# Two graph-network layers with layer norm, then a top-two mixture of experts

A Trainium2 kernel in raw Bass, and a series of changes to it. Each change is traced through the code, then its result is given.

The kernel normalizes node rows, then runs two rounds of neighbour summing plus a two-matrix MLP, and finally a gated mixture of eight experts. Edges, taken in order of destination, are cut into chunks of 128, and a chunk becomes one item for each destination tile that it meets. GpSimd gathers each item's source rows into one of nine `ring` slots, TensorE multiplies them by a one-hot matrix, and VectorE adds the sum into the destination tile of `acc1` or `acc2`. The MLP and expert stages walk `GROUPS` groups of five tiles: TensorE fills the banks, ScalarE applies the activations, and VectorE scales, adds and normalizes. Several buffers share bytes, such as `hb`, `x2` and `xn2` inside `ring`, and `xnT` inside `acc1`. Each engine runs its own stream, and counting semaphores with explicit thresholds order all of them and the DMAs.

## The inputs

The reference program's inputs, by name, type and shape:

~~~text
x: float32 [3125, 256]
src: int32 [53125]
dst: int32 [53125]
L0_gnn_W1a: float32 [256, 512]
L0_gnn_b1a: float32 [512]
L0_gnn_W1b: float32 [512, 512]
L0_gnn_b1b: float32 [512]
L0_gnn_W2a: float32 [512, 512]
L0_gnn_b2a: float32 [512]
L0_gnn_W2b: float32 [512, 256]
L0_gnn_b2b: float32 [256]
L0_gnn_eps1: float32 []
L0_gnn_eps2: float32 []
L0_ffn_Wg: float32 [256, 8]
L0_ffn_bg: float32 [8]
L0_ffn_W1: float32 [8, 256, 512]
L0_ffn_b1: float32 [8, 512]
L0_ffn_W2: float32 [8, 512, 256]
L0_ffn_b2: float32 [8, 256]
~~~

## The kernel

This version passes the check below.

~~~python
from contextlib import ExitStack
import concourse.bass as bass
from concourse import mybir
F32 = mybir.dt.float32
I32 = mybir.dt.int32
ALU = mybir.AluOpType
ACT = mybir.ActivationFunctionType
AX_X = mybir.AxisListType.X
ds = bass.ds
P = 128
LN_EPS = 1e-5
U = 9
AGB = 3
GT = 5
def gnn_moe_kernel(nc, x, src, dst, W1a, b1a, W1b, b1b, W2a, b2a, W2b, b2b, eps1, eps2,
                   Wg, bg, W1, b1, W2, b2, out):
    N, D = x.shape
    H = W1a.shape[1]
    E = Wg.shape[1]
    EDGES = src.shape[0]
    TILES = -(-N // P)
    FULL = N // P
    TAIL = N - FULL * P
    NP = TILES * P
    CHUNKS = -(-EDGES // P)
    EFULL = EDGES // P
    ETAIL = EDGES - EFULL * P
    ITEMS = CHUNKS + TILES
    TURNS = ITEMS // U
    GROUPS = TILES // GT
    GN = GT * P
    HALF = GN // 2
    KD, KH = D // P, H // P
    BLK = 4
    EP = next(p for p in range(P, 0, -1) if EDGES % p == 0)
    EC = EDGES // EP
    assert ITEMS == TURNS * U and TILES == GROUPS * GT and ITEMS + U <= BLK * P and U % AGB == 0
    assert H == 512 and D == 256 and E == 8 and ETAIL > 0 and TAIL > 0 and EFULL == CHUNKS - 1
    with ExitStack() as ctx:
        def sb(name, shape, dt=F32):
            return ctx.enter_context(nc.sbuf_tensor(name, shape, dt))
        def sem(name):
            return ctx.enter_context(nc.semaphore(name))
        xn_d = nc.dram_tensor("xn_d", [NP, D], F32).ap()
        h_d = nc.dram_tensor("h_d", [NP, H], F32).ap()
        edges_d = nc.dram_tensor("edges_d", [CHUNKS + 1, 2 * P], I32).ap()
        item_tile_d = nc.dram_tensor("item_tile_d", [BLK * P], I32).ap()
        xs = sb("xs", [P, TILES, D])
        acc1 = sb("acc1", [P, TILES, D])
        acc2 = sb("acc2", [P, TILES, H])
        ring = sb("ring", [P, U, H])
        xnT = acc1[:, :, :].rearrange("p t d -> p (t d)").rearrange("p (k n) -> p k n", k=KD)
        tmp = acc2[:, :, :].rearrange("p t d -> p (t d)")
        dst_i = tmp[0:EP, 0:EC].bitcast(I32)
        dst_f = tmp[0:EP, EC:2 * EC]
        below = [tmp[0:EP, (t + 1) * EC:(t + 2) * EC] for t in range(TILES)]
        early = ring[:, :, :].rearrange("p u d -> p (u d)")
        item_edges_i = early[:, 0:BLK * 2 * P].bitcast(I32).rearrange("p (b c) -> p b c", b=BLK)
        item_edges_f = early[:, BLK * 2 * P:2 * BLK * 2 * P].rearrange("p (b c) -> p b c", b=BLK)
        w1a = sb("w1a", [P, KD, H])
        w1b = sb("w1b", [P, KH, H])
        w2a = sb("w2a", [P, KH, H])
        w2b = sb("w2b", [P, KH, D])
        wg = sb("wg", [P, KD, E])
        b1a_c = sb("b1a_c", [P, KH])
        b2a_c = sb("b2a_c", [P, KH])
        b1_c = sb("b1_c", [P, E, KH])
        b1b_r = sb("b1b_r", [1, H])
        b2b_r = sb("b2b_r", [1, D])
        bg_r = sb("bg_r", [1, E])
        b2_e = sb("b2_e", [E, D])
        scale1 = sb("scale1", [P, 1])
        scale2 = sb("scale2", [P, 1])
        we1 = sb("we1", [P, 2, KD, H])
        we2 = sb("we2", [P, 2, KH, D])
        ident = sb("ident", [P, P])
        ones = sb("ones", [P, P])
        node_id = sb("node_id", [P, P])
        item_id = sb("item_id", [P, BLK])
        expert_id = sb("expert_id", [P, E])
        pad_rows = sb("pad_rows", [2, 2 * P], I32)
        cnt = sb("cnt", [P, TILES])
        bound = sb("bound", [P, TILES + 1])
        bound_i = sb("bound_i", [P, 2, TILES + 1], I32)
        chunk_lo = sb("chunk_lo", [P, 2, TILES])
        per_tile = sb("per_tile", [P, 6, TILES])
        item_cmp = sb("item_cmp", [P, 2, BLK, TILES - 1])
        item_sum = sb("item_sum", [P, 6, BLK])
        item_chunk_i = sb("item_chunk_i", [P, BLK], I32)
        item_tile_i = sb("item_tile_i", [P, BLK], I32)
        item_tile_r = sb("item_tile_r", [1, BLK * P], I32)
        src_col = sb("src_col", [P, BLK * P], I32)
        dst_col = sb("dst_col", [P, BLK * P])
        idx = sb("idx", [P, U], I32)
        onehot = sb("onehot", [P, U, P])
        stats = sb("stats", [P, TILES, 6])
        mv = sb("mv", [P, TILES, 2])
        ln = sb("ln", [P, 5, TILES])
        stage = sb("stage", [P, 2, H])
        aT = sb("aT", [P, KH, GN])
        hT = sb("hT", [P, KH, GN])
        hb = ring[:, 0:GT, :]
        x2 = ring[:, :, :].rearrange("p u d -> p (u d)")[:, 0:GT * D].rearrange("p (t d) -> p t d", t=GT)
        xn2 = ring[:, :, :].rearrange("p u d -> p (u d)")[:, GT * D:2 * GT * D].rearrange("p (t d) -> p t d", t=GT)
        gates = sb("gates", [P, GT, E])
        top = sb("top", [P, GT, E])
        top_i = sb("top_i", [P, GT, E], mybir.dt.uint32)
        top_f = sb("top_f", [P, GT, E])
        pick = sb("pick", [P, GT, E])
        mask_g = sb("mask_g", [P, GT, E])
        maskT = sb("maskT", [E, GT, P])
        mask = sb("mask", [P, TILES, E])
        bank = [ctx.enter_context(nc.psum_tensor(f"bank{i}", [P, 512], F32)) for i in range(8)]
        s = {}
        def S(name):
            if name not in s:
                s[name] = sem(name)
            return s[name]
        x_in, edges_in, pad_made, pad_put, dst_in = S("x_in"), S("edges_in"), S("pad_made"), S("pad_put"), S("dst_in")
        consts, weights_in, prep, cnt_sum = S("consts"), S("weights_in"), S("prep"), S("cnt_sum")
        chunk_ids, items_in, items_T, tiles_out, tiles_in = (
            S("chunk_ids"), S("items_in"), S("items_T"), S("tiles_out"), S("tiles_in"))
        cols_made, tile_made = S("cols_made"), S("tile_made")
        stats_made, var_made, root_made, rstd_made, xn_made, xn_put, acc1_scaled = (
            S("stats_made"), S("var_made"), S("root_made"), S("rstd_made"), S("xn_made"), S("xn_put"), S("acc1_scaled"))
        gathered = [[S(f"gathered{L}_{u}") for u in range(U)] for L in range(2)]
        idx_ready = [S(f"idx_ready{L}") for L in range(2)]
        onehot_ready = [S(f"onehot_ready{L}") for L in range(2)]
        item_summed = [S(f"item_summed{L}") for L in range(2)]
        item_added = [S(f"item_added{L}") for L in range(2)]
        staged = [S(f"staged{L}") for L in range(2)]
        turned = [S(f"turned{L}") for L in range(2)]
        turned_out = [S(f"turned_out{L}") for L in range(2)]
        up = [S(f"up{L}") for L in range(3)]
        up_out = [S(f"up_out{L}") for L in range(3)]
        down = [S(f"down{L}") for L in range(3)]
        down_out = [S(f"down_out{L}") for L in range(2)]
        h_made, h_scaled = S("h_made"), S("h_scaled")
        h_put = [S(f"h_put{j}") for j in range(GT)]
        x2_stats, x2_var, x2_root, x2_rstd, xn2_made = S("x2_stats"), S("x2_var"), S("x2_root"), S("x2_rstd"), S("xn2_made")
        xn2_turned, xn2_out, gate_sum, gate_out = S("xn2_turned"), S("xn2_out"), S("gate_sum"), S("gate_out")
        topped, masked, mask_turned, mask_T, bias2, moe_added, x2_kept = (
            S("topped"), S("masked"), S("mask_turned"), S("mask_T"), S("bias2"), S("moe_added"), S("x2_kept"))
        xnT_kept = S("xnT_kept")
        expert_in = [S(f"expert_in{i}") for i in range(2)]
        out_put = S("out_put")
        dve = S("dve")
        block = ctx.enter_context(nc.Block())
        @block.sync
        def _(sp):
            tail_rows = x[FULL * P:N, :]
            sp.dma_start(dst_i, dst.rearrange("(p c) -> p c", p=EP)).then_inc(dst_in, 16)
            sp.wait_ge(pad_made, 3)
            sp.dma_start(edges_d[CHUNKS - 1:CHUNKS + 1, :], pad_rows[:, :]).then_inc(pad_put, 16)
            sp.dma_start(xs[:, 0:FULL, :], x[0:FULL * P, :].rearrange("(t p) d -> p t d", p=P)).then_inc(x_in, 16)
            sp.dma_start(xs[0:TAIL, FULL, :], tail_rows).then_inc(x_in, 16)
            for c, a in enumerate((src, dst)):
                sp.dma_start(edges_d[0:EFULL, c * P:c * P + P],
                             a[0:EFULL * P].rearrange("(c e) -> c e", e=P)).then_inc(edges_in, 16)
            sp.wait_ge(pad_put, 16)
            for c, a in enumerate((src, dst)):
                sp.dma_start(edges_d[EFULL:EFULL + 1, c * P:c * P + ETAIL],
                             a[EFULL * P:EDGES].rearrange("(c e) -> c e", c=1)).then_inc(edges_in, 16)
            with nc.allow_non_contiguous_dma(reason="biases as columns, one scalar for all partitions"):
                loads = [
                    (scale1[:, :], eps1.rearrange("(a b) -> a b", a=1).to_broadcast([P, 1])),
                    (scale2[:, :], eps2.rearrange("(a b) -> a b", a=1).to_broadcast([P, 1])),
                    (w1a[:, :, :], W1a.rearrange("(k p) n -> p k n", p=P)),
                    (w1b[:, :, :], W1b.rearrange("(k p) n -> p k n", p=P)),
                    (w2a[:, :, :], W2a.rearrange("(k p) n -> p k n", p=P)),
                    (w2b[:, :, :], W2b.rearrange("(k p) n -> p k n", p=P)),
                    (wg[:, :, :], Wg.rearrange("(k p) n -> p k n", p=P)),
                    (b1a_c[:, :], b1a.rearrange("(k p) -> p k", p=P)),
                    (b2a_c[:, :], b2a.rearrange("(k p) -> p k", p=P)),
                    (b1_c[:, :, :], b1.rearrange("e (k p) -> p e k", p=P)),
                    (b1b_r[:, :], b1b.rearrange("(a n) -> a n", a=1)),
                    (b2b_r[:, :], b2b.rearrange("(a n) -> a n", a=1)),
                    (bg_r[:, :], bg.rearrange("(a n) -> a n", a=1)),
                    (b2_e[:, :], b2),
                ]
                for to, of in loads:
                    sp.dma_start(to, of).then_inc(weights_in, 16)
                sp.wait_ge(tile_made, 1)
                sp.dma_start(item_tile_d.rearrange("(b p) -> p b", p=P), item_tile_i[:, :]).then_inc(tiles_out, 16)
            sp.wait_ge(tiles_out, 16)
            sp.dma_start(item_tile_r[:, :], item_tile_d.rearrange("(a n) -> a n", a=1)).then_inc(tiles_in, 16)
            sp.wait_ge(xn_made, TILES)
            sp.dma_start(xn_d.rearrange("(t p) d -> p t d", p=P), acc1[:, :, :]).then_inc(xn_put, 16)
            with sp.Fori(0, GROUPS) as g:
                for j in range(GT):
                    sp.wait_ge(h_made, g * GT + (j + 1))
                    sp.dma_start(h_d.rearrange("(t p) d -> t p d", p=P)[ds(g * GT + j, 1), :, :].rearrange("t p d -> (t p) d"),
                                 hb[:, j, :]).then_inc(h_put[j], 16)
            def load_expert(e, b):
                sp.dma_start(we1[:, b, :, :], W1[ds(e, 1), :, :].rearrange("e (k p) n -> p (e k) n", p=P)).then_inc(expert_in[b], 16)
                sp.dma_start(we2[:, b, :, :], W2[ds(e, 1), :, :].rearrange("e (k p) n -> p (e k) n", p=P)).then_inc(expert_in[b], 16)
            load_expert(0, 0)
            load_expert(1, 1)
            with sp.Fori(1, E // 2) as q:
                for b in range(2):
                    sp.wait_ge(down[2], q * (2 * TILES) + (b - 1) * TILES)
                    load_expert(q * 2 + b, b)
            sp.wait_ge(moe_added, (E + 1) * TILES)
            sp.dma_start(out[0:FULL * P, :].rearrange("(t p) d -> p t d", p=P), xs[:, 0:FULL, :]).then_inc(out_put, 16)
            sp.dma_start(out[FULL * P:N, :], xs[0:TAIL, FULL, :]).then_inc(out_put, 16)
            sp.wait_ge(out_put, 32)
            sp.wait_ge(weights_in, 16 * 14)
        @block.gpsimd
        def _(pool):
            pool.memset(pad_rows[:, 0:P], 0).then_inc(pad_made, 1)
            pool.memset(pad_rows[:, P:2 * P], -1).then_inc(pad_made, 1)
            pool.memset(xs[:, FULL, :], 0.0).then_inc(pad_made, 1)
            pool.memset(ident[:, :], 0.0).then_inc(consts, 1)
            pool.memset(ones[:, :], 1.0).then_inc(consts, 1)
            for t, n in ((node_id, P), (expert_id, E)):
                pool.iota(t[:, :], [[1, n]], base=0, channel_multiplier=0,
                          allow_small_or_imprecise_dtypes=True).then_inc(consts, 1)
            pool.iota(item_id[:, :], [[P, BLK]], base=0, channel_multiplier=1,
                      allow_small_or_imprecise_dtypes=True).then_inc(consts, 1)
            pool.wait_ge(consts, 5)
            pool.affine_select(out=ident[:, :], in_=ident[:, :], compare_op=ALU.not_equal, fill=1.0,
                               base=0, pattern=[[-1, P]], channel_multiplier=1).then_inc(consts, 1)
            pool.wait_ge(edges_in, 64)
            pool.wait_ge(pad_put, 16)
            pool.wait_ge(chunk_ids, 1)
            for b in range(BLK):
                pool.indirect_dma_start(item_edges_i[:, b, :], None, edges_d[:, :],
                                        bass.IndirectOffsetOnAxis(item_chunk_i[:, b:b + 1], 0)).then_inc(items_in, 16)
            def gathers(L, i0):
                table, W = ((xn_d, D), (h_d, H))[L]
                for u in range(U):
                    pool.wait_ge(idx_ready[L], i0 + (u + 1))
                    pool.nop(nofuse=True)
                    pool.indirect_dma_start(ring[:, u, 0:W], None, table[:, :],
                                            bass.IndirectOffsetOnAxis(idx[:, u:u + 1], 0)).then_inc(gathered[L][u], 16)
            def stage_tiles(L):
                acc, W = ((acc1, D), (acc2, H))[L]
                if L == 0:
                    pool.wait_ge(item_added[0], ITEMS)
                else:
                    pool.wait_ge(item_added[1], ITEMS)
                for j in range(2):
                    pool.tensor_copy(stage[:, j, 0:W], acc[:, j, :]).then_inc(staged[L], 1)
                with pool.Fori(2, TILES - 1, 2) as t:
                    for j in range(2):
                        pool.wait_ge(turned[L], t + (j - 1))
                        pool.tensor_copy(stage[:, j, 0:W], acc[:, ds(t + j, 1), :].rearrange("p t d -> p (t d)")).then_inc(staged[L], 1)
                pool.wait_ge(turned[L], TILES - 2)
                pool.tensor_copy(stage[:, 0, 0:W], acc[:, TILES - 1, :]).then_inc(staged[L], 1)
            pool.wait_ge(xn_put, 16)
            with pool.Fori(0, TURNS) as n:
                gathers(0, n * U)
            stage_tiles(0)
            for j in range(GT):
                pool.wait_ge(h_put[j], 16 * GROUPS)
            pool.wait_ge(down_out[0], TILES)
            with pool.Fori(0, TURNS) as n:
                gathers(1, n * U)
            stage_tiles(1)
        @block.scalar
        def _(act):
            act.wait_ge(var_made, 1)
            act.activation(ln[:, 1, :], ln[:, 0, :], ACT.Sqrt).then_inc(root_made, 1)
            def ids(L, i0, first):
                for u in range(U):
                    if not first:
                        act.wait_ge(item_summed[L], i0 + (u + 1 - U))
                    i = i0 + u
                    act.copy(idx[:, u:u + 1], src_col[:, ds(i, 1)]).then_inc(idx_ready[L], 1)
            def all_ids(L):
                ids(L, 0, True)
                with act.Fori(1, TURNS) as n:
                    ids(L, n * U, False)
            def mlp(L, g):
                K = (KD, KH)[L]
                bias = (b1a_c, b2a_c)[L]
                for j in range(GT):
                    act.wait_ge(turned[L], g * GT + (j + 1))
                    act.copy(aT[:, 0:K, j * P:j * P + P],
                             bank[j % 2][:, 0:K * P].rearrange("p (k n) -> p k n", k=K)).then_inc(turned_out[L], 1)
                for u in range(2 * KH):
                    m, half = u // 2, u % 2
                    act.wait_ge(up[L], g * (2 * KH) + (u + 1))
                    act.activation(hT[:, m, half * HALF:half * HALF + HALF], bank[2 + u % 4][:, 0:HALF], ACT.Relu,
                                   bias=bias[:, m:m + 1]).then_inc(up_out[L], 1)
            act.wait_ge(cols_made, 2)
            all_ids(0)
            act.wait_ge(weights_in, 16 * 14)
            def hidden(g, first):
                mlp(0, g)
                for j in range(GT):
                    act.wait_ge(down[0], g * GT + (j + 1))
                    if not first:
                        act.wait_ge(h_put[j], g * 16)
                        act.wait_ge(down_out[0], g * GT)
                    act.activation(hb[:, j, :], bank[6 + j % 2][:, :], ACT.Relu).then_inc(h_made, 1)
            hidden(0, True)
            with act.Fori(1, GROUPS) as g:
                hidden(g, False)
            all_ids(1)
            with act.Fori(0, GROUPS) as g:
                mlp(1, g)
                act.wait_ge(x2_var, g + 1)
                act.activation(ln[:, 1, 0:GT], ln[:, 0, 0:GT], ACT.Sqrt).then_inc(x2_root, 1)
                for j in range(GT):
                    act.wait_ge(xn2_turned, g * GT + (j + 1))
                    act.copy(aT[:, 0:KD, j * P:j * P + P],
                             bank[j % 2][:, 0:KD * P].rearrange("p (k n) -> p k n", k=KD)).then_inc(xn2_out, 1)
                act.wait_ge(xn2_out, g * GT + GT)
                act.copy(xnT[:, :, ds(g * GN, GN)], aT[:, 0:KD, :]).then_inc(xnT_kept, 1)
                for j in range(GT):
                    act.wait_ge(mask_turned, g * GT + (j + 1))
                    act.copy(maskT[:, j, :], bank[j % 2][0:E, 0:P]).then_inc(mask_T, 1)
            with act.Fori(0, E // 2) as q:
                for b in range(2):
                    with act.Fori(0, GROUPS) as g:
                        for u in range(2 * KH):
                            m, half = u // 2, u % 2
                            act.wait_ge(up[2], q * (4 * GROUPS * KH) + g * (2 * KH) + (b * 2 * GROUPS * KH + u + 1))
                            act.nop(nofuse=True)
                            act.activation(hT[:, m, half * HALF:half * HALF + HALF], bank[2 + u % 4][:, 0:HALF], ACT.Gelu,
                                           bias=b1_c[:, ds(q * 2 + b, 1), m:m + 1].rearrange("p e k -> p (e k)")).then_inc(up_out[2], 1)
        @block.tensor
        def _(pe):
            pe.wait_ge(consts, 6)
            pe.wait_ge(prep, 1)
            pe.matmul(bank[0][:, 0:TILES - 1], ones[0:EP, :], cnt[0:EP, 0:TILES - 1], start=True, stop=True).then_inc(cnt_sum, 1)
            pe.wait_ge(prep, 2)
            for b in range(BLK):
                for c in range(2):
                    pe.transpose(bank[1 + c][:, b * P:b * P + P], item_edges_f[:, b, c * P:c * P + P],
                                 ident[:, :]).then_inc(items_T, 1)
            def sums(L, n, first):
                W = (D, H)[L]
                for u in range(U):
                    i1 = n * U + (u + 1)
                    pe.wait_ge(gathered[L][u], n * 16 + 16)
                    pe.wait_ge(onehot_ready[L], i1)
                    if not (first and u < AGB):
                        pe.wait_ge(item_added[L], i1 - AGB)
                    pe.matmul(bank[3 + u % AGB][:, 0:W], onehot[:, u, :], ring[:, u, 0:W],
                              start=True, stop=True).then_inc(item_summed[L], 1)
            def all_sums(L):
                sums(L, 0, True)
                with pe.Fori(1, TURNS) as n:
                    sums(L, n, False)
            def mlp(L, g):
                K = (KD, KH)[L]
                w = (w1a, w2a)[L]
                wd = (w1b, w2b)[L]
                row = (b1b_r, b2b_r)[L]
                W = (H, D)[L]
                for j in range(GT):
                    pe.wait_ge(staged[L], g * GT + (j + 1))
                    if j >= 2:
                        pe.wait_ge(turned_out[L], g * GT + (j - 1))
                    for k in range(K):
                        mm = pe.transpose(bank[j % 2][:, k * P:k * P + P], stages[L](g, j)[:, k * P:k * P + P], ident[:, :])
                    mm.then_inc(turned[L], 1)
                pe.wait_ge(turned_out[L], g * GT + GT)
                for u in range(2 * KH):
                    m, half = u // 2, u % 2
                    if u >= 4:
                        pe.wait_ge(up_out[L], g * (2 * KH) + (u - 3))
                    for k in range(K):
                        mm = pe.matmul(bank[2 + u % 4][:, 0:HALF], w[:, k, m * P:m * P + P],
                                       aT[:, k, half * HALF:half * HALF + HALF], start=(k == 0), stop=(k == K - 1))
                    mm.then_inc(up[L], 1)
                pe.wait_ge(up_out[L], g * (2 * KH) + 2 * KH)
                for j in range(GT):
                    if j >= 2:
                        pe.wait_ge(down_out[L], g * GT + (j - 1))
                        if L == 0:
                            pe.wait_ge(h_made, g * GT + (j - 1))
                    for k in range(KH):
                        pe.matmul(bank[6 + j % 2][:, 0:W], hT[:, k, j * P:j * P + P], wd[:, k, :],
                                  start=(k == 0), stop=False)
                    pe.matmul(bank[6 + j % 2][:, 0:W], ones[0:1, :], row[:, :], start=False, stop=True).then_inc(down[L], 1)
                pe.wait_ge(down_out[L], g * GT + GT)
                if L == 0:
                    pe.wait_ge(h_made, g * GT + GT)
            stages = [lambda g, j: stage[:, 0, :], lambda g, j: stage[:, 0, :]]
            all_sums(0)
            pe.wait_ge(weights_in, 16 * 14)
            def grp(L, g, par):
                stages[L] = lambda g, j: stage[:, (j + par) % 2, :]
                mlp(L, g)
                if L == 1:
                    gate(g)
            def gate(g):
                pe.wait_ge(xn2_made, g + 1)
                for j in range(GT):
                    if j >= 2:
                        pe.wait_ge(xn2_out, g * GT + (j - 1))
                    for k in range(KD):
                        mm = pe.transpose(bank[j % 2][:, k * P:k * P + P], xn2[:, j, k * P:k * P + P], ident[:, :])
                    mm.then_inc(xn2_turned, 1)
                pe.wait_ge(xn2_out, g * GT + GT)
                for j in range(GT):
                    for k in range(KD):
                        pe.matmul(bank[2][:, j * E:j * E + E], aT[:, k, j * P:j * P + P], wg[:, k, :],
                                  start=(k == 0), stop=False)
                    mm = pe.matmul(bank[2][:, j * E:j * E + E], ones[0:1, :], bg_r[:, :], start=False, stop=True)
                mm.then_inc(gate_sum, 1)
                pe.wait_ge(masked, g + 1)
                for j in range(GT):
                    if j >= 2:
                        pe.wait_ge(mask_T, g * GT + (j - 1))
                    pe.transpose(bank[j % 2][0:E, 0:P], mask_g[:, j, :], ident[:, :]).then_inc(mask_turned, 1)
                for j in range(GT):
                    pe.wait_ge(mask_T, g * GT + (j + 1))
                    if j >= 2:
                        pe.wait_ge(moe_added, g * GT + (j - 1))
                    pe.matmul(bank[6 + j % 2][:, 0:D], maskT[:, j, :], b2_e[:, :], start=True, stop=True).then_inc(bias2, 1)
                pe.wait_ge(moe_added, g * GT + GT)
                pe.wait_ge(xnT_kept, g + 1)
            for L in range(2):
                if L == 1:
                    all_sums(1)
                with pe.Fori(0, GROUPS - 1, 2) as g:
                    grp(L, g, 0)
                    grp(L, g + 1, 1)
                grp(L, GROUPS - 1, 0)
            with pe.Fori(0, E // 2) as q:
                for b in range(2):
                    pe.wait_ge(expert_in[b], q * 32 + 32)
                    pe.nop(nofuse=True)
                    with pe.Fori(0, GROUPS) as g:
                        base = q * (4 * GROUPS * KH) + g * (2 * KH) + b * 2 * GROUPS * KH
                        for u in range(2 * KH):
                            m, half = u // 2, u % 2
                            if u >= 4:
                                pe.wait_ge(up_out[2], base + (u - 3))
                            for k in range(KD):
                                mm = pe.matmul(bank[2 + u % 4][:, 0:HALF], we1[:, b, k, m * P:m * P + P],
                                               xnT[:, k, ds(g * GN + half * HALF, HALF)], start=(k == 0), stop=(k == KD - 1))
                            mm.then_inc(up[2], 1)
                        pe.wait_ge(up_out[2], base + 2 * KH)
                        base = q * (2 * TILES) + g * GT + b * TILES
                        for j in range(GT):
                            if j >= 2:
                                pe.wait_ge(moe_added, base + (TILES + j - 1))
                            for k in range(KH):
                                mm = pe.matmul(bank[6 + j % 2][:, 0:D], hT[:, k, j * P:j * P + P], we2[:, b, k, :],
                                               start=(k == 0), stop=(k == KH - 1))
                            mm.then_inc(down[2], 1)
                        pe.wait_ge(moe_added, base + (TILES + GT))
        @block.vector
        def _(v):
            made = [0]
            def then(ins):
                made[0] += 1
                ins.then_inc(dve, 1)
                v.wait_ge(dve, made[0])
            v.wait_ge(dst_in, 16)
            then(v.tensor_copy(dst_f, dst_i))
            for t in range(1, TILES):
                ins = v.tensor_scalar(below[t], dst_f, float(t * P), None, ALU.is_lt, ALU.add, accum_out=cnt[0:EP, t - 1:t])
            ins.then_inc(prep, 1)
            v.memset(bound[:, 0:1], 0.0)
            v.memset(bound[:, TILES:TILES + 1], float(EDGES))
            v.wait_ge(cnt_sum, 1)
            then(v.tensor_copy(bound[:, 1:TILES], bank[0][:, 0:TILES - 1]))
            v.tensor_copy(bound_i[:, 0, :], bound[:, :])
            then(v.tensor_scalar(bound_i[:, 1, :], bound[:, :], float(P - 1), None, ALU.add))
            then(v.tensor_scalar(bound_i[:, :, :], bound_i[:, :, :], 7, None, ALU.arith_shift_right))
            v.tensor_copy(chunk_lo[:, 0, :], bound_i[:, 0, 0:TILES])
            then(v.tensor_copy(chunk_lo[:, 1, :], bound_i[:, 1, 1:TILES + 1]))
            n_, end_, start_, off_, step_ = (per_tile[:, k, :] for k in range(5))
            then(v.tensor_tensor(n_, chunk_lo[:, 1, :], chunk_lo[:, 0, :], ALU.subtract))
            then(v.tensor_tensor_scan(end_, n_, n_, 0.0, ALU.add, ALU.bypass))
            then(v.tensor_tensor(start_, end_, n_, ALU.subtract))
            then(v.tensor_tensor(off_, chunk_lo[:, 0, :], start_, ALU.subtract))
            then(v.tensor_tensor(step_[:, 1:TILES], off_[:, 1:TILES], off_[:, 0:TILES - 1], ALU.subtract))
            v.wait_ge(consts, 6)
            for b in range(BLK):
                v.tensor_scalar(item_cmp[:, 0, b, :], start_[:, 1:TILES], item_id[:, b:b + 1], None, ALU.is_le)
                ins = v.scalar_tensor_tensor(out=item_cmp[:, 1, b, :], in0=start_[:, 1:TILES], scalar=item_id[:, b:b + 1],
                                             in1=step_[:, 1:TILES], op0=ALU.is_le, op1=ALU.mult)
            then(ins)
            tile_, jump_, past_, chunk_, first_ = (item_sum[:, k, :] for k in range(5))
            v.tensor_reduce(tile_, item_cmp[:, 0, :, :], AX_X, ALU.add)
            v.tensor_reduce(jump_, item_cmp[:, 1, :, :], AX_X, ALU.add)
            then(v.tensor_scalar(past_, item_id[:, :], end_[:, TILES - 1:TILES], float(2 * CHUNKS), ALU.is_ge, ALU.mult))
            v.tensor_copy(item_tile_i[:, :], tile_).then_inc(tile_made, 1)
            then(v.tensor_tensor(chunk_, item_id[:, :], jump_, ALU.add))
            then(v.tensor_tensor(chunk_, chunk_, past_, ALU.add))
            v.tensor_scalar(item_chunk_i[:, :], chunk_, float(CHUNKS), None, ALU.min).then_inc(chunk_ids, 1)
            then(v.tensor_scalar(first_, tile_, float(P), None, ALU.mult))
            v.wait_ge(x_in, 32)
            with v.Fori(0, TILES) as t:
                v.bn_stats(stats[:, ds(t, 1), :].rearrange("p t d -> p (t d)"),
                           xs[:, ds(t, 1), :].rearrange("p t d -> p (t d)")).then_inc(stats_made, 1)
            v.wait_ge(stats_made, TILES)
            def rstd_of(n, roots, roots_value, made_sem, link):
                veps, root, rec, quo, rstd = (ln[:, k, 0:n] for k in range(5))
                mean, half_gap = mv[:, 0:n, 0], mv[:, 0:n, 1]
                st = [stats[:, 0:n, k] for k in range(6)]
                v.tensor_tensor(mean, st[1], st[4], ALU.add)
                v.tensor_tensor(half_gap, st[1], st[4], ALU.subtract)
                link(v.tensor_tensor(veps, st[2], st[5], ALU.add))
                v.tensor_scalar(mean, mean, 0.5, None, ALU.mult)
                link(v.tensor_scalar(half_gap, half_gap, 0.5, None, ALU.mult))
                v.tensor_scalar(veps, veps, 1.0 / D, LN_EPS, ALU.mult, ALU.add)
                link(v.tensor_tensor(half_gap, half_gap, half_gap, ALU.mult))
                v.tensor_tensor(veps, veps, half_gap, ALU.add).then_inc(made_sem, 1)
                v.wait_ge(roots, roots_value)
                link(v.reciprocal(rec, root))
                link(v.tensor_tensor(quo, veps, rec, ALU.mult))
                link(v.tensor_tensor(quo, quo, root, ALU.add))
                link(v.tensor_scalar(quo, quo, 0.5, None, ALU.mult))
                link(v.reciprocal(rstd, quo))
            rstd_of(TILES, root_made, 1, var_made, then)
            with v.Fori(0, TILES) as t:
                v.tensor_scalar(acc1[:, ds(t, 1), :].rearrange("p t d -> p (t d)"),
                                xs[:, ds(t, 1), :].rearrange("p t d -> p (t d)"),
                                mv[:, ds(t, 1), 0:1].rearrange("p t d -> p (t d)"), ln[:, 4, ds(t, 1)],
                                ALU.subtract, ALU.mult).then_inc(xn_made, 1)
            v.wait_ge(items_in, 16 * BLK)
            v.tensor_copy(item_edges_f[:, :, 0:P], item_edges_i[:, :, 0:P])
            for b in range(BLK):
                ins = v.tensor_scalar(item_edges_f[:, b, P:2 * P], item_edges_i[:, b, P:2 * P], first_[:, b:b + 1], None,
                                      ALU.subtract)
            ins.then_inc(prep, 1)
            v.wait_ge(items_T, 2 * BLK)
            v.tensor_copy(src_col[:, :], bank[1][:, :]).then_inc(cols_made, 1)
            v.tensor_copy(dst_col[:, :], bank[2][:, :]).then_inc(cols_made, 1)
            v.wait_ge(weights_in, 16 * 14)
            v.tensor_scalar(scale1[:, :], scale1[:, :], 1.0, None, ALU.add)
            then(v.tensor_scalar(scale2[:, :], scale2[:, :], 1.0, None, ALU.add))
            v.wait_ge(xn_made, TILES)
            v.wait_ge(xn_put, 16)
            then(v.tensor_scalar(acc1[:, :, :], acc1[:, :, :], scale1[:, :], None, ALU.mult))
            v.wait_ge(cols_made, 2)
            v.wait_ge(tiles_in, 16)
            def one_hot(L, i, u):
                v.tensor_scalar(onehot[:, u, :], node_id[:, :], dst_col[:, ds(i, 1)], None,
                                ALU.is_equal).then_inc(onehot_ready[L], 1)
            def add_items(L):
                acc, W = ((acc1, D), (acc2, H))[L]
                for u in range(U):
                    one_hot(L, u, u)
                with v.Fori(0, TURNS) as n:
                    for u in range(U):
                        i = n * U + u
                        t = v.value_load(item_tile_r[0:1, ds(i, 1)], min_val=0, max_val=TILES - 1)
                        at = acc[:, ds(t, 1), :].rearrange("p t d -> p (t d)")
                        v.wait_ge(onehot_ready[L], i + U)
                        v.wait_ge(item_summed[L], i + 1)
                        v.tensor_tensor(at, at, bank[3 + u % AGB][:, 0:W], ALU.add).then_inc(item_added[L], 1)
                        one_hot(L, i + U, u)
            add_items(0)
            with v.Fori(0, GROUPS) as g:
                for j in range(GT):
                    v.wait_ge(h_made, g * GT + (j + 1))
                    v.tensor_scalar(acc2[:, ds(g * GT + j, 1), :].rearrange("p t d -> p (t d)"), hb[:, j, :],
                                    scale2[:, :], None, ALU.mult).then_inc(down_out[0], 1)
            v.wait_ge(down_out[0], TILES)
            add_items(1)
            LINKS = 3 + 5 + 4
            with v.Fori(0, GROUPS) as g:
                for j in range(GT):
                    v.wait_ge(down[1], g * GT + (j + 1))
                    v.tensor_tensor(x2[:, j, :], xs[:, ds(g * GT + j, 1), :].rearrange("p t d -> p (t d)"),
                                    bank[6 + j % 2][:, 0:D], ALU.add).then_inc(down_out[1], 1)
                    v.wait_ge(down_out[1], g * GT + (j + 1))
                    v.bn_stats(stats[:, j, :], x2[:, j, :]).then_inc(x2_stats, 1)
                v.wait_ge(x2_stats, g * GT + GT)
                steps = [0]
                def link(ins):
                    steps[0] += 1
                    ins.then_inc(x2_rstd, 1)
                    v.wait_ge(x2_rstd, g * LINKS + steps[0])
                rstd_of(GT, x2_root, g + 1, x2_var, link)
                for j in range(GT):
                    ins = v.tensor_scalar(xn2[:, j, :], x2[:, j, :], mv[:, j, 0:1], ln[:, 4, j:j + 1],
                                          ALU.subtract, ALU.mult)
                ins.then_inc(xn2_made, 1)
                v.wait_ge(gate_sum, g + 1)
                link(v.tensor_copy(gates[:, :, :], bank[2][:, 0:GT * E].rearrange("p (t e) -> p t e", e=E)))
                v.nop(nofuse=True)
                for j in range(GT):
                    ins = v.max(top[:, j, :], gates[:, j, :])
                link(ins)
                v.nop(nofuse=True)
                for j in range(GT):
                    ins = v.max_index(top_i[:, j, :], top[:, j, :], gates[:, j, :])
                link(ins)
                link(v.tensor_copy(top_f[:, :, :], top_i[:, :, :]))
                assert steps[0] == LINKS
                for j in range(GT):
                    v.tensor_scalar(pick[:, j, :], expert_id[:, :], top_f[:, j, 0:1], None, ALU.is_equal).then_inc(topped, 1)
                    v.wait_ge(topped, g * GT + (j + 1))
                    ins = v.scalar_tensor_tensor(out=mask_g[:, j, :], in0=expert_id[:, :], scalar=top_f[:, j, 1:2],
                                                 in1=pick[:, j, :], op0=ALU.is_equal, op1=ALU.add)
                ins.then_inc(masked, 1)
                v.wait_ge(masked, g + 1)
                v.tensor_copy(mask[:, ds(g * GT, GT), :], mask_g[:, :, :])
                for j in range(GT):
                    v.wait_ge(bias2, g * GT + (j + 1))
                    v.tensor_tensor(xs[:, ds(g * GT + j, 1), :].rearrange("p t d -> p (t d)"), x2[:, j, :],
                                    bank[6 + j % 2][:, 0:D], ALU.add).then_inc(moe_added, 1)
            v.wait_ge(moe_added, TILES)
            with v.Fori(0, E // 2) as q:
                for b in range(2):
                    with v.Fori(0, GROUPS) as g:
                        base = q * (2 * TILES) + g * GT + b * TILES
                        for j in range(GT):
                            v.wait_ge(down[2], base + (j + 1))
                            v.wait_ge(moe_added, base + (TILES + j))
                            at = xs[:, ds(g * GT + j, 1), :].rearrange("p t d -> p (t d)")
                            v.scalar_tensor_tensor(
                                out=at, in0=bank[6 + j % 2][:, 0:D],
                                scalar=mask[:, ds(g * GT + j, 1), ds(q * 2 + b, 1)].rearrange("p t e -> p (t e)"),
                                in1=at, op0=ALU.mult, op1=ALU.add).then_inc(moe_added, 1)
_INS = ['x', 'src', 'dst', 'L0_gnn_W1a', 'L0_gnn_b1a', 'L0_gnn_W1b', 'L0_gnn_b1b', 'L0_gnn_W2a', 'L0_gnn_b2a',
        'L0_gnn_W2b', 'L0_gnn_b2b', 'L0_gnn_eps1', 'L0_gnn_eps2', 'L0_ffn_Wg', 'L0_ffn_bg', 'L0_ffn_W1', 'L0_ffn_b1',
        'L0_ffn_W2', 'L0_ffn_b2']
def kernel(**inputs):
    import numpy as _np
    import concourse.bacc as _bacc
    from concourse import mybir as _mybir
    from concourse.bass_utils import run_bass_kernel_spmd as _run
    nc = _bacc.Bacc("TRN2", target_bir_lowering=False, num_devices=1)
    arrays, args = {}, []
    for name in _INS:
        a = _np.ascontiguousarray(inputs[name]).reshape(_np.shape(inputs[name]) or (1,))
        arrays[f"in_{name}_dram"] = a
        args.append(nc.dram_tensor(f"in_{name}_dram", a.shape, _mybir.dt.from_np(a.dtype), kind="ExternalInput").ap())
    shape = tuple(inputs["x"].shape)
    args.append(nc.dram_tensor("out_0_dram", shape, _mybir.dt.float32, kind="ExternalOutput").ap())
    gnn_moe_kernel(nc, *args)
    r = _run(nc, [arrays], core_ids=[0])
    return r.results[0]["out_0_dram"]
~~~

## The check

Each version is built for the chip and then run in the instruction-level simulator with its race detector on. The run must end, and the outputs must be finite and agree with the reference within bounds. A version can fail by a data race (a PSUM bank conflict among them), a semaphore race, a deadlock, NaN or inf, wrong values, a read of memory that it has not written, or a refusal by the build. The simulator fills memory that was never written with NaN and refuses most reads of bytes that still belong to an earlier tile.

## Change 1, to the kernel above

~~~diff
--- before.py
+++ after.py
@@ -53,10 +53,11 @@
         tmp = acc2[:, :, :].rearrange("p t d -> p (t d)")
         dst_i = tmp[0:EP, 0:EC].bitcast(I32)
         dst_f = tmp[0:EP, EC:2 * EC]
-        below = [tmp[0:EP, (t + 1) * EC:(t + 2) * EC] for t in range(TILES)]
-        early = ring[:, :, :].rearrange("p u d -> p (u d)")
-        item_edges_i = early[:, 0:BLK * 2 * P].bitcast(I32).rearrange("p (b c) -> p b c", b=BLK)
-        item_edges_f = early[:, BLK * 2 * P:2 * BLK * 2 * P].rearrange("p (b c) -> p b c", b=BLK)
+        below = tmp[0:EP, 2 * EC:3 * EC]
+        o = 3 * EC + 1
+        item_edges_i = tmp[:, o:o + BLK * 2 * P].bitcast(I32).rearrange("p (b c) -> p b c", b=BLK)
+        o += BLK * 2 * P
+        item_edges_f = tmp[:, o:o + BLK * 2 * P].rearrange("p (b c) -> p b c", b=BLK)
         w1a = sb("w1a", [P, KD, H])
         w1b = sb("w1b", [P, KH, H])
         w2a = sb("w2a", [P, KH, H])
~~~

The change shrinks `below` to one region of `tmp` and moves `item_edges_i` and `item_edges_f` from `ring` into `acc2` behind it. Two things are to be checked: whether `below[t]` in the vector loop names an output of the same shape as `dst_f`, and whether `item_edges_i` and `item_edges_f` fit in `acc2` and are last read before the layer-0 scaling writes there.

`below` is now one view, `tmp[0:EP, 2 * EC:3 * EC]`, with `EP` partitions of `EC` elements; before, it was a Python list holding one such view per `t`. The vector loop still passes `below[t]`. On a list the index picks a whole view. On a view an integer index drops its dimension, as `acc[:, TILES - 1, :]` does, so `below[t]` is row `t` alone: one dimension of `EC` elements, one element apart. The Trainium skill's SBUF page takes an operand's partitions from dim 0. The output therefore claims `EC` partitions and has no free dimension, while `dst_f` has `EP` partitions of `EC` elements. The first trip, `t = 1`, cannot be built.

The new layout ends at `3 * EC + 1 + 2 * 1024`. The old list ended at `(TILES + 1) * EC` within a row of `TILES * 512`, so `EC` is below 512 and the new end below 3585, which ten tiles already hold. The vector engine passes `v.wait_ge(items_T, 2 * BLK)` before it scales into `acc2`. The placement is harmless, but the build stops at `tensor_scalar`.

Verdict: the build refuses it.

Result: the version was refused by the build.

~~~text
AssertionError: tensor_scalar partition size mismatch: AP[0] has 425 partitions, AP[1] has 125 partitions
  line 633, in kernel: gnn_moe_kernel(nc, *args)
  line 449, in gnn_moe_kernel: @block.vector
  line 459, in _: ins = v.tensor_scalar(below[t], dst_f, float(t * P), None, ALU.is_lt, ALU.add, accum_out=cnt[0:EP, t - 1:t])
~~~

## Change 2, to the kernel above

~~~diff
--- before.py
+++ after.py
@@ -545,7 +545,7 @@
                         i = n * U + u
                         t = v.value_load(item_tile_r[0:1, ds(i, 1)], min_val=0, max_val=TILES - 1)
                         at = acc[:, ds(t, 1), :].rearrange("p t d -> p (t d)")
-                        v.wait_ge(onehot_ready[L], i + U)
+                        v.wait_ge(item_added[L], i)
                         v.wait_ge(item_summed[L], i + 1)
                         v.tensor_tensor(at, at, bank[3 + u % AGB][:, 0:W], ALU.add).then_inc(item_added[L], 1)
                         one_hot(L, i + U, u)
~~~

The change makes each accumulation in `add_items` wait on `item_added[L]` at `i` instead of `onehot_ready[L]` at `i + U`. Two things are to be checked: whether each read of `acc` follows the completed write of the previous add, and whether each rewrite of an `onehot` slot is still ordered after that slot's earlier write and after the matmul that reads it.

Each add raises `item_added[L]` by one, so count `i` says that items 0 to `i - 1` are in `acc`. `v.wait_ge(item_added[L], i)` stands before the `tensor_tensor` that reads and writes `at`, so two consecutive items of one tile cannot overlap. Item 0 asks for 0. Its starting value is complete already: `then` closes the `acc1` scaling, and `v.wait_ge(down_out[0], TILES)` closes that of `acc2`.

Slot `u` holds item `i`, then item `i + 9`. The rewrite `one_hot(L, i + U, u)` follows `v.wait_ge(item_summed[L], i + 1)`. By the Trainium skill's PSUM page, matmuls complete in program order and the vector queue is strict FIFO. Count `i + 1` therefore means that item `i`'s matmul has read the slot, and that matmul waited for `onehot_ready[L]` at `i + 1`, which means that item `i`'s one-hot had landed. One wait covers both orders. Layer 0's nine trailing one-hots stand in the vector queue ahead of the instructions that raise `down_out[0]` to `TILES`, and layer 1 rewrites the slots after that count.

Verdict: it passes the check.

Result: the version passed the check.

## Change 3, to the kernel above

~~~diff
--- before.py
+++ after.py
@@ -286,17 +286,12 @@
             act.wait_ge(cols_made, 2)
             all_ids(0)
             act.wait_ge(weights_in, 16 * 14)
-            def hidden(g, first):
+            with act.Fori(0, GROUPS) as g:
                 mlp(0, g)
                 for j in range(GT):
                     act.wait_ge(down[0], g * GT + (j + 1))
-                    if not first:
-                        act.wait_ge(h_put[j], g * 16)
-                        act.wait_ge(down_out[0], g * GT)
+                    act.wait_ge(h_put[j], g * 16)
                     act.activation(hb[:, j, :], bank[6 + j % 2][:, :], ACT.Relu).then_inc(h_made, 1)
-            hidden(0, True)
-            with act.Fori(1, GROUPS) as g:
-                hidden(g, False)
             all_ids(1)
             with act.Fori(0, GROUPS) as g:
                 mlp(1, g)
~~~

The change folds the scalar engine's `hidden` into one loop over `GROUPS`, waiting on `h_put[j]` in every group and no longer on `down_out[0]`. Two things are to be checked: whether every vector read of `hb` in one group is ordered before the next group's write of it, and whether the `h_put[j]` wait holds back no write in the first group.

The scalar `activation` writes `hb[:, j, :]` in group `g` after `down[0]` reaches `g * GT + (j + 1)`. The vector engine reads that slice into `acc2` and raises `down_out[0]` by one. After its last matmul, TensorE's `mlp(0, g - 1)` passes `pe.wait_ge(down_out[L], g * GT + GT)`, which with `g - 1` put in is `g * 5`: all five vector reads of the previous group. TensorE issues no matmul of group `g` before that, so `down[0]` cannot exceed `g * 5` until those reads are done, and each write needs `g * 5 + j + 1`. The order holds through TensorE.

The store of slot `j` raises its own `h_put[j]` by 16 once per group, so `g * 16` is the full count of all earlier groups' stores, and no other DMA shares it. In group 0 the threshold is 0 and stops nothing. The gathered rows under `hb` are finished with by then: the first transpose waits on `staged[0]`, which is raised after `item_added[0]` reaches `ITEMS`. The loop makes `GROUPS` trips, so `h_made` reaches `TILES`.

Verdict: it passes the check.

Result: the version passed the check.

## Change 4, on top of change 3

~~~diff
--- before.py
+++ after.py
@@ -134,7 +134,7 @@
         up = [S(f"up{L}") for L in range(3)]
         up_out = [S(f"up_out{L}") for L in range(3)]
         down = [S(f"down{L}") for L in range(3)]
-        down_out = [S(f"down_out{L}") for L in range(2)]
+        down_out = [S(f"down_out{L}") for L in range(3)]
         h_made, h_scaled = S("h_made"), S("h_scaled")
         h_put = [S(f"h_put{j}") for j in range(GT)]
         x2_stats, x2_var, x2_root, x2_rstd, xn2_made = S("x2_stats"), S("x2_var"), S("x2_root"), S("x2_rstd"), S("xn2_made")
@@ -200,7 +200,7 @@
                 for b in range(2):
                     sp.wait_ge(down[2], q * (2 * TILES) + (b - 1) * TILES)
                     load_expert(q * 2 + b, b)
-            sp.wait_ge(moe_added, (E + 1) * TILES)
+            sp.wait_ge(down_out[2], E * TILES)
             sp.dma_start(out[0:FULL * P, :].rearrange("(t p) d -> p t d", p=P), xs[:, 0:FULL, :]).then_inc(out_put, 16)
             sp.dma_start(out[FULL * P:N, :], xs[0:TAIL, FULL, :]).then_inc(out_put, 16)
             sp.wait_ge(out_put, 32)
@@ -291,6 +291,7 @@
                 for j in range(GT):
                     act.wait_ge(down[0], g * GT + (j + 1))
                     act.wait_ge(h_put[j], g * 16)
+                    act.wait_ge(down_out[0], g * GT)
                     act.activation(hb[:, j, :], bank[6 + j % 2][:, :], ACT.Relu).then_inc(h_made, 1)
             all_ids(1)
             with act.Fori(0, GROUPS) as g:
@@ -434,12 +435,12 @@
                         base = q * (2 * TILES) + g * GT + b * TILES
                         for j in range(GT):
                             if j >= 2:
-                                pe.wait_ge(moe_added, base + (TILES + j - 1))
+                                pe.wait_ge(down_out[2], base + (j - 1))
                             for k in range(KH):
                                 mm = pe.matmul(bank[6 + j % 2][:, 0:D], hT[:, k, j * P:j * P + P], we2[:, b, k, :],
                                                start=(k == 0), stop=(k == KH - 1))
                             mm.then_inc(down[2], 1)
-                        pe.wait_ge(moe_added, base + (TILES + GT))
+                        pe.wait_ge(down_out[2], base + GT)
         @block.vector
         def _(v):
             made = [0]
@@ -540,7 +541,7 @@
                         i = n * U + u
                         t = v.value_load(item_tile_r[0:1, ds(i, 1)], min_val=0, max_val=TILES - 1)
                         at = acc[:, ds(t, 1), :].rearrange("p t d -> p (t d)")
-                        v.wait_ge(onehot_ready[L], i + U)
+                        v.wait_ge(item_added[L], i)
                         v.wait_ge(item_summed[L], i + 1)
                         v.tensor_tensor(at, at, bank[3 + u % AGB][:, 0:W], ALU.add).then_inc(item_added[L], 1)
                         one_hot(L, i + U, u)
@@ -602,12 +603,12 @@
                         base = q * (2 * TILES) + g * GT + b * TILES
                         for j in range(GT):
                             v.wait_ge(down[2], base + (j + 1))
-                            v.wait_ge(moe_added, base + (TILES + j))
+                            v.wait_ge(down_out[2], base + j)
                             at = xs[:, ds(g * GT + j, 1), :].rearrange("p t d -> p (t d)")
                             v.scalar_tensor_tensor(
                                 out=at, in0=bank[6 + j % 2][:, 0:D],
                                 scalar=mask[:, ds(g * GT + j, 1), ds(q * 2 + b, 1)].rearrange("p t e -> p (t e)"),
-                                in1=at, op0=ALU.mult, op1=ALU.add).then_inc(moe_added, 1)
+                                in1=at, op0=ALU.mult, op1=ALU.add).then_inc(down_out[2], 1)
 _INS = ['x', 'src', 'dst', 'L0_gnn_W1a', 'L0_gnn_b1a', 'L0_gnn_W1b', 'L0_gnn_b1b', 'L0_gnn_W2a', 'L0_gnn_b2a',
         'L0_gnn_W2b', 'L0_gnn_b2b', 'L0_gnn_eps1', 'L0_gnn_eps2', 'L0_ffn_Wg', 'L0_ffn_bg', 'L0_ffn_W1', 'L0_ffn_b1',
         'L0_ffn_W2', 'L0_ffn_b2']
~~~

The change counts expert additions on a new `down_out[2]` instead of `moe_added`, adds a `down_out[0]` wait before `hb` writes, and makes `add_items` wait on `item_added[L]`. Two things are to be checked: whether all `down_out[2]` thresholds match its count from zero, and whether the bias additions to `xs` and their reads of `bank[6]` and `bank[7]` precede the first expert's accesses.

The expert loops make 4 × 2 × `GROUPS` × 5 additions, so `down_out[2]` runs from 0 to `8 * TILES`, the `E * TILES` that the store awaits. `base` counts the additions before a group. Addition `j` waits for `base + j`, all earlier ones. TensorE's matmul `j` reuses the bank read by addition `j - 2`, which raises the count to `base + (j - 1)`, the awaited value. `base + GT` frees both banks for the next group.

The bias additions raise `moe_added` to `TILES`. The last `gate` holds TensorE on `pe.wait_ge(moe_added, g * GT + GT)`, equal to `TILES`, before the expert loop, so banks 6 and 7 have been read. `v.wait_ge(moe_added, TILES)` likewise puts every bias write of `xs` before the first expert read.

The `hb` wait for `g * GT` is met by the vector reads of the groups before `g`, which wait for those groups' `h_made`, so it cannot block itself. In `add_items`, count `i` on `item_added[L]` completes the previous add. `item_summed[L]` at `i + 1` still guards the slot, since that matmul waited for its `onehot_ready[L]`.

Verdict: it passes the check.

Result: the version passed the check.
